# Reordering the ScalarE per-tile step: exponentials, partial-sum evacuation and row sums

A Trainium2 kernel in raw Bass, reviewed for correctness before it was run.

## The reference

~~~python
import numpy as np
import jax
import jax.numpy as jnp
def _softmax(x, axis=-1):
    return jax.nn.softmax(x, axis=axis)
def _gelu(x):
    return jax.nn.gelu(x, approximate=True)
def _silu(x):
    return jax.nn.silu(x)
def _sigmoid(x):
    return jax.nn.sigmoid(x)
def _layernorm(x, axis=-1, eps=1e-05):
    m = jnp.mean(x, axis=axis, keepdims=True)
    v = jnp.var(x, axis=axis, keepdims=True)
    return (x - m) / jnp.sqrt(v + eps)
def _scatter_add(tgt, idx, src, axis=0):
    return tgt.at[idx].add(src)
def _segment_sum(src, seg, n):
    return jax.ops.segment_sum(src, seg, n)
kernel_name = 'mk_rec_standalone_d1_rec_r8_7b5d07'
def setup_inputs(seed: int=0):
    np.random.seed(seed)
    _w = jnp.asarray
    def _rec_inputs():
        import jax
        import jax.numpy as jnp
        _rk = jax.random.key(seed)
        r_padded_embeddings = -0.000161372 + 0.999968 * jax.random.normal(jax.random.fold_in(_rk, 1), (512, 200, 128), jnp.float32)
        r_lengths = jax.random.randint(jax.random.fold_in(_rk, 2), (512,), 1, 200, jnp.int32)
        return (r_padded_embeddings, r_lengths)
    r_padded_embeddings, r_lengths = _rec_inputs()
    def _L0_rec_setup():
        import jax, jax.numpy as jnp
        import numpy as np
        LN_EPS = 1e-05
        key = jax.random.key(seed)
        k1, k2, k3 = jax.random.split(key, 3)
        B, L, D = (512, 200, 128)
        padded_embeddings = jax.random.normal(k1, (B, L, D), dtype=jnp.float32)
        lengths = jnp.maximum(jax.random.randint(k2, (B,), 0, L), 1).astype(jnp.int64)
        w_att = jax.random.normal(k3, (D,), dtype=jnp.float32) * (1.0 / np.sqrt(D))
        b_att = jnp.zeros((1,), dtype=jnp.float32)
        ln_gamma = jnp.ones((D,), dtype=jnp.float32)
        ln_beta = jnp.zeros((D,), dtype=jnp.float32)
        return {'padded_embeddings': padded_embeddings, 'lengths': lengths, 'w_att': w_att, 'b_att': b_att, 'ln_gamma': ln_gamma, 'ln_beta': ln_beta}
    _L0_rec_all = _L0_rec_setup()
    _L0_rec_in = {k: v for k, v in _L0_rec_all.items() if k in ('w_att', 'b_att', 'ln_gamma', 'ln_beta')}
    del _L0_rec_all
    return {'r_padded_embeddings': r_padded_embeddings, 'r_lengths': r_lengths, 'L0_rec_w_att': _L0_rec_in['w_att'], 'L0_rec_b_att': _L0_rec_in['b_att'], 'L0_rec_ln_gamma': _L0_rec_in['ln_gamma'], 'L0_rec_ln_beta': _L0_rec_in['ln_beta']}
def reference(r_padded_embeddings, r_lengths, L0_rec_w_att, L0_rec_b_att, L0_rec_ln_gamma, L0_rec_ln_beta):
    import jax
    import jax.numpy as jnp
    def _L0_rec_ref(padded_embeddings, lengths, w_att, b_att, ln_gamma, ln_beta):
        import jax, jax.numpy as jnp
        import numpy as np
        LN_EPS = 1e-05
        scores = jnp.einsum('bld,d->bl', padded_embeddings, w_att) + b_att[0]
        L = padded_embeddings.shape[1]
        mask = jnp.arange(L)[None, :] < lengths[:, None]
        scores = jnp.where(mask, scores, -jnp.inf)
        attn = jax.nn.softmax(scores, axis=-1)
        pooled = jnp.einsum('bld,bl->bd', padded_embeddings, attn)
        mu = jnp.mean(pooled, axis=-1, keepdims=True)
        var = jnp.var(pooled, axis=-1, keepdims=True)
        normed = (pooled - mu) * jax.lax.rsqrt(var + LN_EPS)
        return normed * ln_gamma + ln_beta
    y = _L0_rec_ref(r_padded_embeddings, r_lengths, L0_rec_w_att, L0_rec_b_att, L0_rec_ln_gamma, L0_rec_ln_beta)
    return y
_drawn_inputs = setup_inputs
def setup_inputs(seed=0):
    import zlib
    import numpy as np
    out = dict(_drawn_inputs(seed))
    spreads = {'L0_rec_ln_gamma': (1.0, 0.2), 'L0_rec_ln_beta': (0.0, 0.1)}
    factors = {}
    for name, (base, spread) in spreads.items():
        noise = np.random.default_rng([zlib.crc32(name.encode()), seed]).standard_normal(out[name].shape)
        drawn = base * np.exp(spread * noise) if base else spread * noise
        out[name] = jnp.asarray(drawn.astype(out[name].dtype))
    for name, factor in factors.items():
        out[name] = (out[name] * factor).astype(out[name].dtype)
    return out
~~~

## The kernel before

This version passed the check below.

~~~python
from contextlib import ExitStack
import concourse.bass as bass
from concourse import mybir
ALU = mybir.AluOpType
ACT = mybir.ActivationFunctionType
AX_X = mybir.AxisListType.X
F32 = mybir.dt.float32
I32 = mybir.dt.int32
P = 128
LN_EPS = 1e-5
MASKED = -3.0e38
def attention_pool_layernorm(nc, x, lengths, w_att, b_att, ln_gamma, ln_beta, out):
    B, L, D = x.shape
    SEGS = 8
    ROWS = L // SEGS
    TB = P // SEGS
    TILES = B // TB
    PB = 2 * TB
    GROUPS = P // PB
    SLOTS = 2 * GROUPS
    ROUNDS = TILES // SLOTS
    BUFS = 4
    POOL_ROWS = 9
    HALF = (POOL_ROWS + 1) // 2
    QUAD = 32
    CHAIN_AT = 2
    assert L % SEGS == 0 and D == P and PB == 32 and TILES % SLOTS == 0 and SLOTS % BUFS == 0
    x_tiles = x.rearrange("(t b) (s j) d -> t (b s) (j d)", b=TB, s=SEGS)
    out_rounds = out.rearrange("(g p) d -> g p d", p=P)
    len_tiles = lengths.rearrange("(t b) -> t b", b=TB)
    with ExitStack() as ctx:
        def sb(name, shape, dt=F32):
            return ctx.enter_context(nc.sbuf_tensor(name, shape, dt))
        def psum(name, shape):
            return ctx.enter_context(nc.psum_tensor(name, shape, F32))
        def sem(name):
            return ctx.enter_context(nc.semaphore(name))
        xs = [sb(f"x_slot{s}", [P, ROWS, D]) for s in range(SLOTS)]
        w_rep = sb("w_rep", [P, D])
        gamma_rep = sb("gamma_rep", [P, D])
        beta_rep = sb("beta_rep", [P, D])
        b_rep = sb("b_rep", [P, 1])
        ident = sb("ident", [P, P])
        sel = sb("sel", [P, 3 * TB])
        fold = sb("fold", [P, PB])
        len_i = sb("len_i", [TILES, TB], I32)
        len_f = sb("len_f", [TILES, TB])
        len_off = sb("len_off", [TILES, TB])
        len_end = sb("len_end", [TILES, TB])
        len_exp = sb("len_exp", [TILES, TB, SEGS])
        len_p = sb("len_p", [P, TILES])
        pos = sb("pos", [P, ROWS])
        is_pad = sb("is_pad", [P, TILES, ROWS])
        penalty = sb("penalty", [P, TILES, ROWS])
        dve_prods = sb("dve_prods", [P, 2, ROWS - POOL_ROWS, D])
        pool_prods = sb("pool_prods", [P, 2, POOL_ROWS, D])
        scores = sb("scores", [P, BUFS, ROWS])
        masked = sb("masked", [P, BUFS, ROWS])
        seg_max = sb("seg_max", [P, BUFS, QUAD])
        turned = sb("turned", [P, BUFS, QUAD])
        batch_max = sb("batch_max", [P, BUFS, QUAD // SEGS])
        spread_max = sb("spread_max", [P, BUFS, QUAD])
        neg_max = sb("neg_max", [P, BUFS, QUAD])
        probs = sb("probs", [P, BUFS, ROWS])
        seg_sum = sb("seg_sum", [P, BUFS])
        weights = sb("weights", [P, BUFS, ROWS, PB])
        partial = sb("partial", [P, 2, D])
        raw = sb("raw", [P, ROUNDS, D])
        stats = sb("stats", [P, ROUNDS, 6])
        mean_var = sb("mean_var", [P, ROUNDS, 2])
        eps_z2 = sb("eps_z2", [P, ROUNDS])
        std = sb("std", [P, ROUNDS])
        rstd = sb("rstd", [P, ROUNDS])
        scaled = sb("scaled", [P, ROUNDS, D])
        result = sb("result", [P, ROUNDS, D])
        w_ps = psum("w_ps", [P, 512])
        len_ps = psum("len_ps", [P, 512])
        partial_ps = [psum(f"partial_ps{k}", [P, 512]) for k in range(2)]
        raw_ps = psum("raw_ps", [P, 512])
        z_ps = psum("z_ps", [P, 512])
        w_landed = sem("w_landed")
        len_landed = sem("len_landed")
        b_landed = sem("b_landed")
        gamma_landed = sem("gamma_landed")
        beta_landed = sem("beta_landed")
        select_step = sem("select_step")
        consts_made = sem("consts_made")
        zeros_written = sem("zeros_written")
        setup_step = sem("setup_step")
        len_exp_ready = sem("len_exp_ready")
        len_p_ready = sem("len_p_ready")
        w_ps_ready = sem("w_ps_ready")
        x_landed = [sem(f"x_landed{s}") for s in range(SLOTS)]
        dve_scores = sem("dve_scores")
        prods_ready = sem("prods_ready")
        act_scores = sem("act_scores")
        masked_ready = sem("masked_ready")
        seg_max_ready = sem("seg_max_ready")
        turned_ready = sem("turned_ready")
        batch_max_ready = sem("batch_max_ready")
        spread_max_ready = sem("spread_max_ready")
        neg_max_ready = sem("neg_max_ready")
        probs_ready = sem("probs_ready")
        weights_ready = sem("weights_ready")
        tiles_summed = sem("tiles_summed")
        partial_copied = sem("partial_copied")
        raw_summed = sem("raw_summed")
        z_summed = sem("z_summed")
        raw_copied = sem("raw_copied")
        stats_ready = sem("stats_ready")
        mean_var_ready = sem("mean_var_ready")
        eps_z2_ready = sem("eps_z2_ready")
        std_ready = sem("std_ready")
        rstd_ready = sem("rstd_ready")
        scaled_ready = sem("scaled_ready")
        result_ready = sem("result_ready")
        out_written = sem("out_written")
        def row_vector(v):
            return v.rearrange("(o d) -> o d", o=1)
        def each_step(step, eng):
            for s in range(SLOTS):
                step(0, s, lambda back, s=s: (s - back, s - back) if s >= back else None)
            with eng.Fori(1, ROUNDS) as g:
                for s in range(SLOTS):
                    step(g, s, lambda back, g=g, s=s: (SLOTS * g + s - back, (s - back) % SLOTS))
        LAST = TILES - 1
        block = ctx.enter_context(nc.Block())
        @block.sync
        def _(sp):
            def load(g, s):
                sp.dma_start(xs[s][:, :, :].rearrange("p j d -> p (j d)"),
                             x_tiles[g * SLOTS + s]).then_inc(x_landed[s], 16)
            sp.dma_start(w_rep[:, :], row_vector(w_att).broadcast_to([P, D])).then_inc(w_landed, 16)
            sp.dma_start(len_i[:, :], len_tiles).then_inc(len_landed, 16)
            sp.dma_start(b_rep[:, :], row_vector(b_att).broadcast_to([P, 1])).then_inc(b_landed, 16)
            for s in range(SLOTS):
                load(0, s)
            sp.dma_start(gamma_rep[:, :], row_vector(ln_gamma).broadcast_to([P, D])).then_inc(gamma_landed, 16)
            sp.dma_start(beta_rep[:, :], row_vector(ln_beta).broadcast_to([P, D])).then_inc(beta_landed, 16)
            with sp.Fori(1, ROUNDS) as g:
                for s in range(SLOTS):
                    sp.wait_ge(tiles_summed, (g - 1) * SLOTS + s + 1)
                    load(g, s)
            for g in range(ROUNDS):
                sp.wait_ge(result_ready, g + 1)
                sp.dma_start(out_rounds[g], result[:, g, :]).then_inc(out_written, 16)
            sp.wait_ge(out_written, 16 * ROUNDS)
        @block.gpsimd
        def _(pool):
            pool.memset(ident[:, :], 1.0).then_inc(select_step, 1)
            pool.memset(sel[:, :], 1.0).then_inc(select_step, 1)
            pool.wait_ge(select_step, 2)
            pool.affine_select(out=ident[:, :], in_=ident[:, :], compare_op=ALU.is_equal, fill=0.0, base=0,
                               pattern=[[-1, P]], channel_multiplier=1).then_inc(consts_made, 1)
            pool.affine_select(out=sel[:, :], in_=sel[:, :], compare_op=ALU.is_ge, fill=0.0, base=SEGS * TB,
                               pattern=[[-SEGS, 3 * TB]], channel_multiplier=1).then_inc(select_step, 1)
            pool.wait_ge(select_step, 3)
            pool.affine_select(out=sel[:, :], in_=sel[:, :], compare_op=ALU.is_ge, fill=0.0,
                               base=SEGS - 1 - SEGS * TB,
                               pattern=[[SEGS, 3 * TB]], channel_multiplier=-1).then_inc(consts_made, 1)
            pool.iota(pos[:, :], pattern=[[1, ROWS]], base=0, channel_multiplier=ROWS,
                      allow_small_or_imprecise_dtypes=True).then_inc(consts_made, 1)
            pool.iota(len_off[:, :], pattern=[[L, TB]], base=0, channel_multiplier=0,
                      allow_small_or_imprecise_dtypes=True).then_inc(consts_made, 1)
            pool.memset(seg_max[:, :, :], 0.0).then_inc(zeros_written, 1)
            pool.memset(weights[:, :, :, :].rearrange("p b j c -> p (b j c)"), 0.0).then_inc(zeros_written, 1)
            pool.wait_ge(consts_made, 4)
            pool.wait_ge(zeros_written, 2)
            pool.wait_ge(w_landed, 16)
            def multiply(g, s, two_back):
                pool.wait_ge(x_landed[s], 16 * (g + 1))
                if two_back:
                    pool.wait_ge(act_scores, two_back[0] + 1)
                for lo, hi in ((0, HALF), (HALF, POOL_ROWS)):
                    pool.tensor_tensor(pool_prods[:, s % 2, lo:hi, :], xs[s][:, lo:hi, :],
                                       w_rep[:, :].unsqueeze(1).to_broadcast([P, hi - lo, D]),
                                       ALU.mult).then_inc(prods_ready, 1)
            def spread(t, s, reused):
                b, half = s % BUFS, s % 2
                pool.wait_ge(probs_ready, t + 1)
                if reused:
                    pool.wait_ge(tiles_summed, t - BUFS + 1)
                pool.tensor_tensor(
                    weights[:, b, :, half * TB:(half + 1) * TB],
                    probs[:, b, :].unsqueeze(2).to_broadcast([P, ROWS, TB]),
                    sel[:, TB:2 * TB].unsqueeze(1).to_broadcast([P, ROWS, TB]),
                    ALU.mult).then_inc(weights_ready, 1)
            def step(g, s, back):
                multiply(g, s, back(2))
                if back(1):
                    spread(*back(1), reused=back(1 + BUFS) is not None)
            each_step(step, pool)
            spread(LAST, LAST % SLOTS, True)
        @block.scalar
        def _(act):
            act.wait_ge(w_landed, 16)
            act.copy(w_ps[:, 0:D], w_rep[:, :]).then_inc(w_ps_ready, 1)
            def sum_rows(s, lo, hi):
                for j in range(lo, hi):
                    done = act.activation(pool_prods[:, s % 2, j, :], pool_prods[:, s % 2, j, :], ACT.Copy,
                                          accum_out=scores[:, s % BUFS, j:j + 1])
                    if j == POOL_ROWS - 1:
                        done.then_inc(act_scores, 1)
            def exponentials(t, s):
                b = s % BUFS
                act.wait_ge(neg_max_ready, t + 1)
                act.activation(probs[:, b, :], masked[:, b, :], ACT.Exp, bias=neg_max[:, b, 0:1],
                               accum_out=seg_sum[:, b:b + 1]).then_inc(probs_ready, 1)
            def copy_partial(t, s):
                par = (s // 2) % 2
                act.wait_ge(tiles_summed, t + 2)
                act.copy(partial[:, par, :], partial_ps[par][:, 0:D]).then_inc(partial_copied, 1)
            def step(g, s, back):
                t = SLOTS * g + s
                act.wait_ge(prods_ready, 2 * t + 1)
                if back(BUFS):
                    act.wait_ge(masked_ready, back(BUFS)[0] + 1)
                sum_rows(s, 0, HALF)
                if s % 2 == 1 and back(3):
                    copy_partial(*back(3))
                act.wait_ge(prods_ready, 2 * t + 2)
                sum_rows(s, HALF, HALF + 1)
                if back(1):
                    exponentials(*back(1))
                sum_rows(s, HALF + 1, POOL_ROWS)
                if s == 1 and back(SLOTS):
                    square_z(g - 1)
            def square_z(g):
                act.wait_ge(z_summed, GROUPS * (g + 1))
                act.activation(eps_z2[:, bass.ds(g, 1)], z_ps[:, 0:1], ACT.Square,
                               scale=LN_EPS ** 0.5).then_inc(eps_z2_ready, 1)
            each_step(step, act)
            exponentials(LAST, LAST % SLOTS)
            def deviation(g):
                act.wait_ge(eps_z2_ready, g + 1)
                act.wait_ge(mean_var_ready, g + 1)
                act.activation(std[:, g:g + 1], mean_var[:, g, 1:2], ACT.Sqrt,
                               bias=eps_z2[:, g:g + 1]).then_inc(std_ready, 1)
            for g in range(ROUNDS - 1):
                deviation(g)
            square_z(ROUNDS - 1)
            copy_partial(LAST - 1, (LAST - 1) % SLOTS)
            deviation(ROUNDS - 1)
        @block.tensor
        def _(pe):
            pe.wait_ge(consts_made, 4)
            pe.wait_ge(len_exp_ready, 1)
            pe.matmul(len_ps[:, 0:TILES], len_exp[:, :, :].rearrange("t b s -> t (b s)"),
                      ident[0:TILES, 0:TILES], start=True, stop=True).then_inc(len_p_ready, 1)
            def weighted_sums(t, s):
                pe.wait_ge(weights_ready, t + 1)
                for j in range(ROWS):
                    m = (s % 2) * ROWS + j
                    q = m % GROUPS
                    done = pe.matmul(partial_ps[(s // 2) % 2][PB * q:PB * (q + 1), 0:D], weights[:, s % BUFS, j, :],
                                     xs[s][:, j, :], start=(m < GROUPS), stop=(m >= 2 * ROWS - GROUPS))
                done.then_inc(tiles_summed, 1)
            def sum_z(s):
                rows, b = slice(PB * (s // 2), PB * (s // 2 + 1)), s % BUFS
                pe.matmul(z_ps[rows, 0:1], sel[:, TB:3 * TB], seg_sum[:, b:b + 1], start=True, stop=False)
                pe.matmul(z_ps[rows, 0:1], sel[:, 0:2 * TB], seg_sum[:, b + 1:b + 2],
                          start=False, stop=True).then_inc(z_summed, 1)
            def fold_groups(pair, s):
                rows, par = slice(PB * (s // 2), PB * (s // 2 + 1)), (s // 2) % 2
                pe.wait_ge(partial_copied, pair + 1)
                pe.matmul(raw_ps[rows, 0:D], fold[:, :], partial[:, par, :],
                          start=True, stop=True).then_inc(raw_summed, 1)
            def step(g, s, back):
                if back(1):
                    weighted_sums(*back(1))
                if s % 2 == 0 and back(2):
                    if s == 2 and back(SLOTS):
                        pe.wait_ge(eps_z2_ready, g)
                    sum_z(back(2)[1])
                if s % 2 == 1 and back(3):
                    if s == 3 and back(SLOTS):
                        pe.wait_ge(raw_copied, g)
                    fold_groups(GROUPS * g + (s - 3) // 2, back(3)[1])
            each_step(step, pe)
            weighted_sums(LAST, LAST % SLOTS)
            sum_z((LAST - 1) % SLOTS)
            fold_groups(TILES // 2 - 1, (LAST - 1) % SLOTS)
        @block.vector
        def _(dve):
            dve.wait_ge(len_landed, 16)
            dve.wait_ge(consts_made, 4)
            dve.tensor_copy(len_f[:, :], len_i[:, :]).then_inc(setup_step, 1)
            dve.tensor_reduce(fold[:, :], ident[:, :].rearrange("p (q c) -> p c q", q=GROUPS), AX_X,
                              ALU.add).then_inc(setup_step, 1)
            dve.wait_ge(setup_step, 2)
            dve.tensor_tensor(len_end[:, :], len_f[:, :], len_off[:, :], ALU.add).then_inc(setup_step, 1)
            dve.wait_ge(setup_step, 3)
            dve.tensor_copy(len_exp[:, :, :],
                            len_end[:, :].unsqueeze(2).to_broadcast([TILES, TB, SEGS])).then_inc(len_exp_ready, 1)
            dve.wait_ge(len_p_ready, 1)
            dve.tensor_copy(len_p[:, :], len_ps[:, 0:TILES]).then_inc(setup_step, 1)
            dve.wait_ge(setup_step, 4)
            dve.tensor_tensor(is_pad[:, :, :], pos[:, :].unsqueeze(1).to_broadcast([P, TILES, ROWS]),
                              len_p[:, :].unsqueeze(2).to_broadcast([P, TILES, ROWS]),
                              ALU.is_ge).then_inc(setup_step, 1)
            dve.wait_ge(setup_step, 5)
            dve.wait_ge(b_landed, 16)
            dve.tensor_scalar(penalty[:, :, :], is_pad[:, :, :], MASKED, b_rep[:, 0:1],
                              ALU.mult, ALU.add).then_inc(setup_step, 1)
            dve.wait_ge(setup_step, 6)
            dve.wait_ge(zeros_written, 2)
            dve.wait_ge(w_ps_ready, 1)
            def score_rows(s, lo, hi):
                for j in range(lo, hi):
                    done = dve.tensor_tensor_reduce(dve_prods[:, s % 2, j - POOL_ROWS, :], xs[s][:, j, :],
                                                    w_ps[:, 0:D], 1.0, 0.0, ALU.mult, ALU.add,
                                                    scores[:, s % BUFS, j:j + 1])
                    if j == ROWS - 1:
                        done.then_inc(dve_scores, 1)
            def mask(t, s):
                b = s % BUFS
                dve.wait_ge(dve_scores, t + 1)
                dve.wait_ge(act_scores, t + 1)
                dve.tensor_tensor(masked[:, b:b + 1, :], scores[:, b:b + 1, :], penalty[:, bass.ds(t, 1), :],
                                  ALU.add).then_inc(masked_ready, 1)
            def segment_max(t, s):
                b = s % BUFS
                dve.wait_ge(masked_ready, t + 1)
                dve.tensor_reduce(seg_max[:, b, 0:1], masked[:, b, :], AX_X, ALU.max).then_inc(seg_max_ready, 1)
            def turn(t, s):
                b = s % BUFS
                dve.wait_ge(seg_max_ready, t + 1)
                dve.transpose(turned[:, b, :], seg_max[:, b, :]).then_inc(turned_ready, 1)
            def across_segments(t, s):
                b = s % BUFS
                dve.wait_ge(turned_ready, t + 1)
                dve.tensor_reduce(batch_max[:, b, :], turned[:, b, :].rearrange("p (b s) -> p b s", s=SEGS),
                                  AX_X, ALU.max).then_inc(batch_max_ready, 1)
            def negate_and_spread(t, s):
                b = s % BUFS
                dve.wait_ge(batch_max_ready, t + 1)
                dve.tensor_scalar(spread_max[:, b, :].rearrange("p (b s) -> p b s", s=SEGS),
                                  batch_max[:, b, :].unsqueeze(2).to_broadcast([P, QUAD // SEGS, SEGS]),
                                  -1.0, None, ALU.mult).then_inc(spread_max_ready, 1)
            def turn_back(t, s):
                b = s % BUFS
                dve.wait_ge(spread_max_ready, t + 1)
                dve.transpose(neg_max[:, b, :], spread_max[:, b, :]).then_inc(neg_max_ready, 1)
            CHAIN = (mask, segment_max, turn, across_segments, negate_and_spread, turn_back)
            def step(g, s, back):
                dve.wait_ge(x_landed[s], 16 * (g + 1))
                if back(2):
                    dve.wait_ge(dve_scores, back(2)[0] + 1)
                row = POOL_ROWS + CHAIN_AT
                score_rows(s, POOL_ROWS, row)
                for link in CHAIN:
                    if back(1):
                        link(*back(1))
                    score_rows(s, row, row + 1)
                    row += 1
                score_rows(s, row, ROWS)
                if s == 2 and back(SLOTS):
                    dve.wait_ge(raw_summed, GROUPS * g)
                    dve.bn_stats(stats[:, bass.ds(g - 1, 1), :].rearrange("p o d -> p (o d)"),
                                 raw_ps[:, 0:D]).then_inc(stats_ready, 1)
                    dve.tensor_copy(raw[:, bass.ds(g - 1, 1), :].rearrange("p o d -> p (o d)"),
                                    raw_ps[:, 0:D]).then_inc(raw_copied, 1)
            each_step(step, dve)
            for link in CHAIN:
                link(LAST, LAST % SLOTS)
            def moments(g):
                dve.wait_ge(stats_ready, g + 1)
                dve.bn_aggr(mean_var[:, g, :], stats[:, g, :]).then_inc(mean_var_ready, 1)
            def centre(g, r):
                dve.wait_ge(mean_var_ready, g + 1)
                dve.scalar_tensor_tensor(scaled[:, g, :], r, mean_var[:, g, 0:1], gamma_rep[:, :],
                                         ALU.subtract, ALU.mult).then_inc(scaled_ready, 1)
            def normalise(g):
                dve.wait_ge(std_ready, g + 1)
                dve.reciprocal(rstd[:, g:g + 1], std[:, g:g + 1]).then_inc(rstd_ready, 1)
                dve.wait_ge(rstd_ready, g + 1)
                dve.wait_ge(scaled_ready, g + 1)
                dve.scalar_tensor_tensor(result[:, g, :], scaled[:, g, :], rstd[:, g:g + 1], beta_rep[:, :],
                                         ALU.mult, ALU.add).then_inc(result_ready, 1)
            dve.wait_ge(gamma_landed, 16)
            dve.wait_ge(beta_landed, 16)
            dve.wait_ge(raw_copied, ROUNDS - 1)
            for g in range(ROUNDS - 1):
                moments(g)
                centre(g, raw[:, g, :])
            for g in range(ROUNDS - 1):
                normalise(g)
            g = ROUNDS - 1
            dve.wait_ge(raw_summed, TILES // 2)
            dve.bn_stats(stats[:, g, :], raw_ps[:, 0:D]).then_inc(stats_ready, 1)
            moments(g)
            centre(g, raw_ps[:, 0:D])
            normalise(g)
_INS = ['r_padded_embeddings', 'r_lengths', 'L0_rec_w_att', 'L0_rec_b_att', 'L0_rec_ln_gamma', 'L0_rec_ln_beta']
def kernel(**inputs):
    import numpy as _np
    import concourse.bacc as _bacc
    from concourse import mybir as _mybir
    from concourse.bass_utils import run_bass_kernel_spmd as _run
    nc = _bacc.Bacc("TRN2", target_bir_lowering=False, num_devices=1)
    arrays, args = {}, []
    for name in _INS:
        a = _np.ascontiguousarray(inputs[name])
        arrays[f"in_{name}_dram"] = a
        args.append(nc.dram_tensor(f"in_{name}_dram", a.shape, _mybir.dt.from_np(a.dtype), kind="ExternalInput").ap())
    B, _, D = inputs['r_padded_embeddings'].shape
    args.append(nc.dram_tensor("out_dram", (B, D), _mybir.dt.float32, kind="ExternalOutput").ap())
    attention_pool_layernorm(nc, *args)
    r = _run(nc, [arrays], core_ids=[0])
    return r.results[0]["out_dram"]
~~~

## The change

The ScalarE step for tile `t` now runs the softmax exponentials of tile `t-1` after two row sums instead of six. This lets GpSimd's `spread` and TensorE's `weighted_sums` for that tile start earlier. The PSUM evacuation `copy_partial` moves behind the row sums so that it no longer delays `act_scores`. All waits and increments keep their semaphores and values.

~~~diff
--- before.py
+++ after.py
@@ -22,8 +22,9 @@
     BUFS = 4
     POOL_ROWS = 9
     HALF = (POOL_ROWS + 1) // 2
     QUAD = 32
+    EXP_AT = 2
     CHAIN_AT = 2
     assert L % SEGS == 0 and D == P and PB == 32 and TILES % SLOTS == 0 and SLOTS % BUFS == 0
     x_tiles = x.rearrange("(t b) (s j) d -> t (b s) (j d)", b=TB, s=SEGS)
     out_rounds = out.rearrange("(g p) d -> g p d", p=P)
@@ -214,16 +215,16 @@
                 t = SLOTS * g + s
                 act.wait_ge(prods_ready, 2 * t + 1)
                 if back(BUFS):
                     act.wait_ge(masked_ready, back(BUFS)[0] + 1)
-                sum_rows(s, 0, HALF)
+                sum_rows(s, 0, EXP_AT)
+                if back(1):
+                    exponentials(*back(1))
+                sum_rows(s, EXP_AT, HALF)
+                act.wait_ge(prods_ready, 2 * t + 2)
+                sum_rows(s, HALF, POOL_ROWS)
                 if s % 2 == 1 and back(3):
                     copy_partial(*back(3))
-                act.wait_ge(prods_ready, 2 * t + 2)
-                sum_rows(s, HALF, HALF + 1)
-                if back(1):
-                    exponentials(*back(1))
-                sum_rows(s, HALF + 1, POOL_ROWS)
                 if s == 1 and back(SLOTS):
                     square_z(g - 1)
             def square_z(g):
                 act.wait_ge(z_summed, GROUPS * (g + 1))
~~~

## The check

The check is the build for the chip, then a run in the instruction-level simulator with its race detector on. The run must end, and the outputs must be finite and agree with the reference within bounds. The ways it can end:

A. it passes
B. a data race: two accesses to the same memory (SBUF, PSUM or DRAM) that nothing orders, a PSUM bank conflict among them
C. a semaphore race: a wait that different increments can meet, or an increment or clear that is not ordered with a wait and can change what the wait sees
D. deadlock or hang: instructions wait on each other for ever, whether the build finds the cycle, the simulator stops, or the run times out
E. NaN or inf turns up in an output or on the way
F. wrong values: finite, but they differ from the reference by more than the check allows
G. a read of memory that was never written or still holds another tile's data, or an access out of bounds
H. the build refuses the kernel: no space, an operand or instruction that the hardware rules do not allow, or a check of the builder such as low-precision accumulation
I. the chip stops the program with an error

## The review, before the run

The constants are TILES=32, SLOTS=8, ROUNDS=4, BUFS=4, POOL_ROWS=9, HALF=5 and ROWS=25. Only the order inside the ScalarE `step` changes, so the question is which orderings depended on the old positions.

**Counts.** Rows 0–1, 2–4 and 5–8 cover all nine rows once. `act_scores` still rises once per tile, at j=8. `probs_ready`, `partial_copied` and `eps_z2_ready` rise as often as before.

**Deadlock.**
- `exponentials(t-1)` waits `neg_max_ready >= t`. DVE step t supplies this from `act_scores >= t`, which is complete after ACT step t-1.
- `prods_ready` 2t+1 and 2t+2 come from `multiply(t)`, which precedes `spread(t-1)` on GpSimd.
- `copy_partial(t-3)` waits `tiles_summed >= t-1`. That is PE step t-1, fed by exponentials of ACT step t-1.
- `fold_groups` and the `eps_z2_ready` wait on PE need only ACT work that needs nothing later from PE. No cycle was found.

**`pool_prods`, `scores`, `masked`, `neg_max`.** Reuse is still guarded by `act_scores` and `masked_ready`. The exponentials now precede the tile's `act_scores` increment by a wider margin. Safe.

**`partial_ps`, `partial`.** Pair p+2 enters the bank only after PE passed `pe.wait_ge(partial_copied, pair + 1)` for pair p. The next write of `partial[par]` waits for `tiles_summed` beyond the fold that read it. Both are independent of where the copy sits in the step. `z_ps` is still held by `eps_z2_ready`.

**`probs`.** `exponentials(t-1)` overwrites the buffer of tile t-5, read by `spread(t-5)`. For odd t the last copy was in ACT step t-2, which waited `tiles_summed >= t-3`. That implies `weighted_sums(t-4)`, hence `spread(t-5)`. Safe.

**`seg_sum`.** This is the place to trust least. `exponentials(t-1)` writes column (t-1)%4 through `accum_out=seg_sum[:, b:b+1]`. The previous occupant, tile t-5, is read by `sum_z`. No semaphore wait guards this reuse directly, so the order must come from an earlier ScalarE wait.

- Even t: `sum_z` for pair (t-6, t-5) is in PE step t-4. The copy in ACT step t-1 waited `tiles_summed >= t-2`, which is PE step t-2. Ordered.
- Odd t, before: `copy_partial(t-3)` stood ahead of the exponentials and waited `tiles_summed >= t-1`, set in PE step t-1. `sum_z(t-5, t-4)` is in PE step t-3. Matmuls complete in program order (the Trainium skill, "PSUM — Partial Sum Buffer"), so the read was finished.
- Odd t, after: that copy now follows the exponentials. The latest `tiles_summed` wait is from ACT step t-2, for value t-3. `weighted_sums(t-4)` sets it in PE step t-3, and in that step `weighted_sums(*back(1))` runs **before** `sum_z(back(2)[1])`. The increment therefore says nothing about `sum_z`.

Take t=5. `exponentials(4)` writes `seg_sum[:, 0:1]`. `sum_z` for tiles 0 and 1 reads column 0 in PE step 2, after the matmul that raises `tiles_summed` to 2. ScalarE has seen only that value 2, from `copy_partial(0)` in step 3.

The other routes do not close it:
- `prods_ready >= 11` passes through `spread(3)`, which has no `tiles_summed` wait; in steady state `spread(t-2)` waits only for t-5.
- `x_landed` depends on `tiles_summed` eight tiles back.
- `neg_max_ready` comes from DVE, whose only steady-state PE wait is `raw_summed` at s==2, too old for the exponentials at s=1, s=5 and s=7.
- In the per-tile step, `z_summed` is waited on only in `square_z` at s==1. It covers the s=3 case of later rounds, but not s=5 or s=7, nor the exponentials at s=1, which run before it.

So a ScalarE write and a TensorE read of the same SBUF column are unordered on most odd tiles. In time `sum_z` probably runs well before the overwrite, so the values would likely be right. A detector that follows semaphore order should still report the pair. The pass chance rests on a detector that looks only at overlap in time.

**Shapes, dtypes, initialisation.** Unchanged.

A 0.15, B 0.79, C 0.01, D 0.02, E 0.005, F 0.015, G 0.005, H 0.003, I 0.002

Forecast: B

## The result

The version failed with a data race.

~~~text
RaceCondition: Single-core race (core 0)
WRITE(seg_sum) without proper synchronization with prior op READ(seg_sum) which is PE instruction #52, but this WRITE is only synchronized with PE instructions through #51.
Prior Instruction I-720 :  PE Matmult out=[dt.float32@z_ps_set:[[512, 32], [1, 1]]] in=[dt.float32@seg_sum_set:[[4, 128], [1, 1]], dt.float32@sel_set+16:[[48, 128], [1, 32]]] start_tensor_calc=True stop_tensor_calc=False tile_size=(128, 32) tile_position=(0, 0) 
Current Instruction I-397 : ACT Activation wait:S[neg_max_ready]>=5 out=[dt.float32@probs_set:[[100, 128], [1, 25]], dt.float32@seg_sum_set:[[4, 128], [1, 1]]] in=[dt.float32@masked_set:[[100, 128], [1, 25]], dt.float32@neg_max_set:[[128, 128], [1, 1]], 1, 0] func=ActivationFunctionType.Exp  update:S[probs_ready]++1
Prior Instruction Traceback:
  File
~~~

## The repair

A later version passed the same check. Against the failing version:

~~~diff
--- before.py
+++ after.py
@@ -202,8 +202,10 @@
                                           accum_out=scores[:, s % BUFS, j:j + 1])
                     if j == POOL_ROWS - 1:
                         done.then_inc(act_scores, 1)
-            def exponentials(t, s):
-                b = s % BUFS
+            def exponentials(t, s, z_done):
+                b = s % BUFS
+                if z_done is not None:
+                    act.wait_ge(z_summed, z_done)
                 act.wait_ge(neg_max_ready, t + 1)
                 act.activation(probs[:, b, :], masked[:, b, :], ACT.Exp, bias=neg_max[:, b, 0:1],
                                accum_out=seg_sum[:, b:b + 1]).then_inc(probs_ready, 1)
@@ -218,7 +220,7 @@
                     act.wait_ge(masked_ready, back(BUFS)[0] + 1)
                 sum_rows(s, 0, EXP_AT)
                 if back(1):
-                    exponentials(*back(1))
+                    exponentials(*back(1), back(1 + BUFS) and GROUPS * g + (s - 1 - BUFS) // 2 + 1)
                 sum_rows(s, EXP_AT, HALF)
                 act.wait_ge(prods_ready, 2 * t + 2)
                 sum_rows(s, HALF, POOL_ROWS)
@@ -231,7 +233,7 @@
                 act.activation(eps_z2[:, bass.ds(g, 1)], z_ps[:, 0:1], ACT.Square,
                                scale=LN_EPS ** 0.5).then_inc(eps_z2_ready, 1)
             each_step(step, act)
-            exponentials(LAST, LAST % SLOTS)
+            exponentials(LAST, LAST % SLOTS, (LAST - BUFS) // 2 + 1)
             def deviation(g):
                 act.wait_ge(eps_z2_ready, g + 1)
                 act.wait_ge(mean_var_ready, g + 1)
~~~

## Why

**The fault.** `exponentials` writes one column of `seg_sum` through `accum_out=seg_sum[:, b:b + 1]`, with `b = s % BUFS` and BUFS=4. `sum_z` on TensorE reads that column. No wait in the failing version was written for this reuse. In the passing version the order came indirectly, from `copy_partial`, which waits `act.wait_ge(tiles_summed, t + 2)` and stood before the exponentials in every odd step from step 3 on.

The change put `exponentials(*back(1))` after two row sums and `copy_partial(*back(3))` after all nine. On odd steps the wait then follows the write that it used to protect.

**The message, counted out.**
- Counting matmuls only, the `len_ps` matmul is #1. `weighted_sums(0)` in PE step 1 is #2 to #26, and `weighted_sums(1)` in PE step 2 is #27 to #51.
- #51 raises `tiles_summed` to 2. The next matmul, #52, is the first of `sum_z(0)`. It reads `seg_sum` column 0 with `sel` at offset 16 (TB), start true and stop false, as printed.
- The write waits `neg_max_ready>=5`, so it is `exponentials(4)` in ACT step 5, and it writes column 4 % 4 = 0.
- ACT's newest knowledge of PE at that point is `copy_partial(0)` in step 3, which waited `tiles_summed >= 2`. That is #51, one instruction short of the reader.
- Before the change, `copy_partial(2)` came first in step 5 and waited `tiles_summed >= 4`. That increment is in PE step 4, after `sum_z(0)` in program order.

In PE's `step`, `weighted_sums(*back(1))` precedes `sum_z(back(2)[1])`, which is why that increment cannot vouch for the read. On even steps the copy of the preceding odd step waits for an increment two PE steps beyond the read, so those stay ordered.

**The repair.** The line that cures it is `act.wait_ge(z_summed, z_done)` ahead of the Exp. `z_summed` is raised by the second matmul of `sum_z`, so reaching the value means that both reads of the pair are complete.

The value is right. The previous occupant in step (g, s) is tile 8g+s-5, whose pair is 4g+(s-5)//2, and `GROUPS * g + (s - 1 - BUFS) // 2 + 1` is that pair plus one. For step 5 it is 1. `back(1 + BUFS)` gives None for the first four tiles, whose columns have no earlier reader.

This is a real order between the last read and the next write, and the repaired version passed.

By the counts, some of the new waits only restate an existing order. These are those on even steps, at s=3 of later rounds (covered by `square_z` at s=1), and in the final call. There, tile 31 replaces tile 27 and waits for 14, while `copy_partial(28)` had already waited `tiles_summed >= 30`. No run separates them from the rest. The repair leaves EXP_AT and the placement of `copy_partial` alone, so the early exponentials are kept.

**Not settled.** The tool reported one pair. By the counts, s=5 of later rounds, s=7 of every round and s=1 of later rounds were equally unordered (not run). The message also does not show whether the two accesses came close in time, or whether any value was wrong.

## On a chip

The missing order is real on a chip, since the architecture overview in the Trainium skill says that the engines run independently and that unsynchronised access to the same memory is a hazard. For the reported pair, harm would need TensorE to lag between #51 and #52 while ScalarE runs on to `exponentials(4)`; `sum_z` would then read a later tile's sums, and by the code that alters only the `eps_z2` term of the deviation. How likely or how large this is, no run shows.

## The review in hindsight

The review was right in letter, buffer, instruction pair and trip. The deciding step was to ask what `tiles_summed` proves about `sum_z`: "in that step `weighted_sums(*back(1))` runs **before** `sum_z(back(2)[1])`. The increment therefore says nothing about `sum_z`." Its worked case, t=5 with `exponentials(4)` on column 0 and only the value 2 seen from `copy_partial(0)`, is the pair that the tool printed. It also closed the other routes (`prods_ready`, `x_landed`, `neg_max_ready`, `z_summed`) one by one, which made the conclusion firm.

One wording slip: "on most odd tiles" should say odd steps. The exponentials of an odd step belong to an even tile, as in its own example.

## What to carry to other kernels

When instructions move within one engine's program, list every wait that they cross and ask which buffers beyond the one the wait was written for relied on it. A wait for one purpose may be the only order behind another buffer's reuse. An increment says nothing about what its engine does after that instruction, so check whether the reader comes before or after it in program order. For a reused buffer, look for a wait that covers its last reader's completion, and recompute its value from the previous occupant's index.
